# A change to a kernel

A Trainium2 kernel in raw Bass. Each change is traced through the code before it is run; then its result is given, and at the end why.

## The inputs

The reference program's inputs, by name, type and shape:

~~~text
L0_attn_x: float32 [2, 1024, 128]
L0_attn_wq: float32 [128, 128]
L0_attn_bq: float32 [128]
L0_attn_wk: float32 [128, 128]
L0_attn_bk: float32 [128]
L0_attn_wv: float32 [128, 128]
L0_attn_bv: float32 [128]
L0_attn_wo: float32 [128, 128]
L0_attn_bo: float32 [128]
L0_ffn_w1_w: float32 [512, 128]
L0_ffn_w1_s: float32 [512]
L0_ffn_w2_w: float32 [512, 128]
L0_ffn_w2_s: float32 [512]
L0_ffn_h1_w: float32 [512, 512]
L0_ffn_h1_s: float32 [512]
L0_ffn_h2_w: float32 [512, 512]
L0_ffn_h2_s: float32 [512]
L0_ffn_w3_w: float32 [128, 512]
L0_ffn_w3_s: float32 [128]
~~~

## The kernel

This version passes the check below. Parts that the changes do not touch are left out, as marked.

~~~python
from contextlib import ExitStack
import concourse.bass as bass
from concourse import mybir
ALU = mybir.AluOpType
ACT = mybir.ActivationFunctionType
AX = mybir.AxisListType
F32 = mybir.dt.float32
BF16 = mybir.dt.bfloat16
P = 128
B, L, D = 2, 1024, 128
H, DH = 16, 8
HID = 512
TOK = B * L
SCALE = 1.0 / H ** 0.5
EPS = 1e-5
C = 512
NC_ = TOK // C
HG = 4
NG = H // HG
G_ALL = B * NG
QC = L // C
U_ALL = G_ALL * QC
KT = L // P
PARTS = 3
ROWS = DH * PARTS * PARTS
MROWS = ROWS + PARTS
QT = C // P
TURNS = HG * QT
LEAD = 7
TSTEP = 5
PER = 4
STEPS = PER * KT
ITERS = U_ALL // PER
LOAD_INC = [16 * (PARTS + 1), 16 * PARTS]
STORE_INC = 16 * PARTS
MROW_INC = 16
MT = HID // P
TILES = C // P
ST_BANK = [0, 1, 7, 1]
MAX_BANK, PV_BANK, T_BANK = 2, 6, 7
JOB_BANKS = [0, 1, 6, 7]
WO_BANK, X1T_BANK, INEXACT_BANK = [2, 3, 6, 7], [5, 4, 6, 7], 4
GATE_BANK, GELU_BANK, W3_BANK = 0, 4, 0
SLICE = {"w1": 0, "w2": 1, "h1": 2, "h2": 2 + MT, "w3": 2 + 2 * MT}
SLICES = 3 + 2 * MT
WINDOWS = (2, 3, 4, 2)
FLAGGED = 8
ORDER = [("gate", 0), ("gate", 1), ("h1", 0), ("h1", 1), ("gate", 2), ("gate", 3)]
ORDER += [("h1", c) for c in (2, 3)] + [("h2", c) for c in range(NC_)]
RING = 4
MOVES = [(0, 0, 8), (1, 0, 6), (1, 6, 7), (1, 7, 8)]
MOVED = [16 * HG * NG, 16 * HG * (NG - 1), 16 * HG, 16 * HG]
PIECES = [(3, 0, 2), (3, 2, 4)]
DVE_JOBS = [0, 1, 3]
JOBS = [("k", 0), ("k", 1), ("q", 0), ("q", 1), ("k", 2), ("k", 3), ("q", 2), ("q", 3)]
def build(nc, xT, x, wqT, wkT, wvT, woT, bq, bk, bv, bo, w1T, w2T, h1T, h2T, w3T,
          w1s, w2s, h1s, h2s, w3s, k_dram, q_dram, den_dram, out):
    with ExitStack() as ctx:
        def sb(name, shape, dt=F32):
            return ctx.enter_context(nc.sbuf_tensor(name, shape, dt))
        def sem(name):
            return ctx.enter_context(nc.semaphore(name))
        xT_sb = sb("xT_sb", [P, TOK])
        xres = sb("xres", [P, TOK // P, D])
        wq_sb, wk_sb, wv_sb = (sb(f"w{n}_sb", [P, D]) for n in "qkv")
        wo_sb = wq_sb
        w_sb = sb("w_sb", [P, SLICES, HID])
        w_first = sb("w_first", [P, SLICES, HID], BF16)
        w_more = w_sb[:, :, :].rearrange("p n c -> p (n c)").bitcast(BF16)\
            .rearrange("p (n a c) -> p n a c", a=2, c=HID)
        w_left = sb("w_left", [P, HID])
        bq_sb, bk_sb = sb("bq_sb", [P, 1]), sb("bk_sb", [P, 1])
        bv_bc, bo_bc, s3_bc = (sb(n, [P, D]) for n in ("bv_bc", "bo_bc", "s3_bc"))
        s_sb = {n: sb(f"{n}_sb", [P, MT]) for n in ("w1s", "w2s", "h1s", "h2s")}
        ident, ident_bf = sb("ident", [P, P]), sb("ident_bf", [P, P], BF16)
        arena = [sb(f"arena{n}", [P, PARTS * MT * TOK], BF16) for n in range(2)]
        hid = [a[:, :].rearrange("p (i m t) -> p i m t", i=PARTS, m=MT) for a in arena]
        qk = arena[0][:, 0:4 * HG * L]
        qx = qk[:, 0:2 * HG * L].rearrange("p (s c h t) -> p s c h t", s=2, c=QC, h=HG)
        kx = qk[:, 2 * HG * L:4 * HG * L].rearrange("p (s h t) -> p s h t", s=2, h=HG)
        proj = arena[0][:, 4 * HG * L:].bitcast(F32).rearrange("p (n c) -> p n c", c=C)
        attn = arena[1][:, 0:2 * U_ALL * C].bitcast(F32).rearrange("p (u c) -> p u c", c=C)
        probs = arena[1][:, 2 * U_ALL * C:].bitcast(F32).rearrange("p (s h c) -> p s h c", s=2, h=HG)
        prt = sb("prt", [P, 2 * PARTS * TOK], BF16)
        part = {n: prt[:, a * PARTS * TOK:(a + 1) * PARTS * TOK].rearrange("p (i t) -> p i t", i=PARTS)
                for a, n in enumerate("qk")}
        den = prt[:, 0:2 * TOK].bitcast(F32)
        x1T = prt[:, 2 * TOK:5 * TOK].rearrange("p (i t) -> p i t", i=PARTS)
        gate = prt[:, 5 * TOK:6 * TOK].bitcast(F32).rearrange("p (s c) -> p s c", s=2)
        attn_c = xT_sb
        den_c = [sb(f"den_c{n}", [P, 16 * k]) for n, k in enumerate((8, 6, 1, 1))]
        v_sb = sb("v_sb", [P, G_ALL, KT, HG * DH])
        v_pad = sb("v_pad", [P, 2, KT, HG, 32])
        negmax = sb("negmax", [P, 2, TURNS])
        zeros = sb("zeros", [P, TURNS])
        mrest = sb("mrest", [P, TURNS])
        mpart = sb("mpart", [P, 2, P // TURNS, TURNS], BF16)
        mT = sb("mT", [P, 2, P], BF16)
        x1 = v_sb[:, :, :, :].rearrange("p g k e -> p (g k e)").rearrange("p (t d) -> p t d", d=D)
        hf = sb("hf", [P, RING, C])
        nonzero = hf[:, :, :].rearrange("p n c -> p (n c)").bitcast(BF16)\
            .rearrange("p (n c) -> p n c", c=HID)
        ones = sb("ones", [P, 1], BF16)
        inexact = sb("inexact", [1, 1], mybir.dt.int32)
        z = sb("z", [P, 2, TILES, D])
        xr = z[:, :, :, :].rearrange("p s t d -> p s (t d)")
        any_more = sb("any_more", [1, 1])
        warmed = sb("warmed", [P, 1])
        stats, mv = sb("stats", [P, TILES, 6]), sb("mv", [P, 2, TILES, 2])
        veps, rstd, power = sb("veps", [P, 2, TILES]), sb("rstd", [P, 2, TILES]), sb("power", [P, TILES])
        ps = ctx.enter_context(nc.psum_tensor("ps", [P, 8, C], F32))
        ps_t = ps[:, T_BANK, :].bitcast(BF16)[:, 0:P]
        in_x = [sem(f"in_x{c}") for c in range(NC_)]
        in_k, in_q, in_v = sem("in_k"), sem("in_q"), sem("in_v")
        in_bk, in_bq = sem("in_bk"), sem("in_bq")
        in_mid = sem("in_mid")
        in_ffn = sem("in_ffn")
        zeros_set = sem("zeros_set")
        rows_set = sem("rows_set")
        ones_set = sem("ones_set")
        ident_ready = sem("ident_ready")
        job_done = sem("job_done")
        v_proj = sem("v_proj")
        proj_ready = sem("proj_ready")
        split_act = sem("split_act")
        split_dve = sem("split_dve")
        split_q0 = sem("split_q0")
        split_pool = sem("split_pool")
        v_ready = sem("v_ready")
        k_out = [sem(f"k_out{b}") for b in range(B)]
        q_out = [sem(f"q_out{c}") for c in range(NC_)]
        rows_in = [[sem(f"rows_in{s}{c}") for c in range(QC)] for s in range(2)]
        v_staged = sem("v_staged")
        max_scores = sem("max_scores")
        max_taken = sem("max_taken")
        msplit_step = sem("msplit_step")
        max_split = sem("max_split")
        max_turned = sem("max_turned")
        max_copied = sem("max_copied")
        mrow_in = [sem(f"mrow_in{s}") for s in range(2)]
        scores = sem("scores")
        exp_done = sem("exp_done")
        pv_done = sem("pv_done")
        unit_out = sem("unit_out")
        moved = [sem(f"moved{n}") for n in range(len(MOVES))]
        den_in = [sem(f"den_in{n}") for n in range(len(MOVES))]
        den_ready = sem("den_ready")
        den_out = sem("den_out")
        den_back = [sem(f"den_back{n}") for n in range(len(MOVES))]
        xres_ready = sem("xres_ready")
        in_w = sem("in_w")
        w_step = sem("w_step")
        flagged = sem("flagged")
        counted = sem("counted")
        inexact_set = sem("inexact_set")
        chunk_normed = sem("chunk_normed")
        wo_done = sem("wo_done")
        z_step = sem("z_step")
        z_ready = sem("z_ready")
        stats_ready = sem("stats_ready")
        var_ready = sem("var_ready")
        pow_step = sem("pow_step")
        rstd_ready = sem("rstd_ready")
        x1_ready = sem("x1_ready")
        x1_turned = sem("x1_turned")
        x1_split = sem("x1_split")
        x1T_ready = sem("x1T_ready")
        tile_mm = sem("tile_mm")
        tile_act = sem("tile_act")
        gated = sem("gated")
        part1 = sem("part1")
        left1 = sem("left1")
        part2 = sem("part2")
        hid_ready = sem("hid_ready")
        last_step = sem("last_step")
        last_ready = sem("last_ready")
        w3_done = sem("w3_done")
        out_ready = sem("out_ready")
        out_in = sem("out_in")
        block = ctx.enter_context(nc.Block())
        @block.sync
        def _(sp):
            xT_c = xT.rearrange("p (c t) -> c p t", c=NC_)
            sp.dma_start(xT_sb[:, 0:C], xT_c[0]).then_inc(in_x[0], 16)
            sp.dma_start(bk_sb[:], bk).then_inc(in_bk, 16)
            sp.dma_start(xT_sb[:, C:2 * C], xT_c[1]).then_inc(in_x[1], 16)
            sp.dma_start(bq_sb[:], bq).then_inc(in_bq, 16)
            sp.dma_start(wv_sb[:], wvT).then_inc(in_v, 16)
            for c in range(2, NC_):
                sp.dma_start(xT_sb[:, c * C:(c + 1) * C], xT_c[c]).then_inc(in_x[c], 16)
            sp.dma_start(bv_bc[:], bv.partition_broadcast(P)).then_inc(in_v, 16)
            def store_k(b, i):
                sp.dma_start(k_dram[i, :, b * NG:(b + 1) * NG].rearrange("d g h t -> (g h) d t"),
                             part["k"][:, i, b * L:(b + 1) * L]).then_inc(k_out[b], 16)
            def store_q(c, i):
                b, qc = c // QC, c % QC
                sp.dma_start(q_dram[i, :, qc, b * NG:(b + 1) * NG].rearrange("d g h t -> (g h) d t"),
                             part["q"][:, i, c * C:(c + 1) * C]).then_inc(q_out[c], 16)
            def load_k(g, slot):
                src = k_dram[:, :, bass.ds(g, 1)].rearrange("j d o h t -> o (j d) (h t)")
                sp.dma_start(kx[0:ROWS, slot].rearrange("r h t -> r (h t)"),
                             src.broadcast_to([PARTS, PARTS * DH, HG * L])).then_inc(rows_in[slot][0], 16)
            def load_q(g, slot, qc):
                for i in range(PARTS):
                    r = slice(DH * PARTS * i, DH * PARTS * (i + 1))
                    src = q_dram[i, :, qc, bass.ds(g, 1)].rearrange("d o h t -> o d (h t)")
                    sp.dma_start(qx[r, slot, qc].rearrange("r h t -> r (h t)"),
                                 src.broadcast_to([PARTS, DH, HG * C])).then_inc(rows_in[slot][qc], 16)
            def load_rows(g, slot):
                load_k(g, slot)
                load_q(g, slot, 0)
                load_q(g, slot, 1)
            def load_max(i, w):
                slot, qc = w // QC % 2, w % QC
                sp.wait_ge(max_copied, i * PER + w + 1)
                sp.dma_start(qx[ROWS:MROWS, slot, qc, :, :].rearrange("i h t -> i (h t)"),
                             mT[0:PARTS * TURNS, w % 2, :]).then_inc(mrow_in[w % 2], 16)
            sp.wait_ge(rows_set, 1)
            for i in range(PARTS):
                if i == 0:
                    sp.wait_ge(split_act, 2)
                else:
                    sp.wait_ge(split_dve, 4 + i)
                store_k(0, i)
            for i in range(PARTS):
                if i > 0:
                    sp.wait_ge(split_q0, 1 + i)
                else:
                    sp.wait_ge(split_act, 3)
                store_q(0, i)
            sp.wait_ge(k_out[0], STORE_INC)
            load_k(0, 0)
            sp.wait_ge(q_out[0], STORE_INC)
            load_q(0, 0, 0)
            sp.wait_ge(split_dve, 3 * 3)
            for i in range(PARTS):
                store_q(1, i)
            sp.wait_ge(q_out[1], STORE_INC)
            load_q(0, 0, 1)
            sp.wait_ge(rows_set, 2)
            load_rows(1, 1)
            load_max(0, 0)
            sp.wait_ge(split_pool, 2 * 3)
            for i in range(PARTS):
                store_k(1, i)
            for c in range(QC):
                sp.wait_ge(split_pool, (3 + c) * 3)
                for i in range(PARTS):
                    store_q(QC + c, i)
            sp.wait_ge(k_out[1], STORE_INC)
            for c in (2, 3):
                sp.wait_ge(q_out[c], STORE_INC)
            for dst, src in ((w_sb[:, SLICE["w1"], :], w1T), (w_sb[:, SLICE["w2"], :], w2T),
                             (w_sb[:, SLICE["h1"]:SLICE["h1"] + MT, :], h1T.rearrange("(k p) o -> p k o", p=P)),
                             (w_sb[:, SLICE["h2"]:SLICE["h2"] + MT, :], h2T.rearrange("(k p) o -> p k o", p=P)),
                             (w_sb[:, SLICE["w3"], :].rearrange("p (k o) -> p k o", k=MT),
                              w3T.rearrange("(k p) o -> p k o", p=P))):
                sp.dma_start(dst, src).then_inc(in_w, 16)
            with sp.Fori(0, ITERS - 1) as i:
                load_max(i, 1)
                load_max(i, 2)
                sp.wait_ge(scores, i * (STEPS * HG) + STEPS * HG // 2)
                load_rows(i * 2 + 2, 0)
                load_max(i, 3)
                load_max(i, 4)
                sp.wait_ge(scores, i * (STEPS * HG) + STEPS * HG)
                load_rows(i * 2 + 3, 1)
            sp.dma_start(xres[:], x.rearrange("(t p) d -> p t d", p=P)).then_inc(in_mid, 16)
            sp.dma_start(bo_bc[:], bo.partition_broadcast(P)).then_inc(in_mid, 16)
            sp.dma_start(wo_sb[:], woT).then_inc(in_mid, 16)
            for dst, src in ((s3_bc[:], w3s.partition_broadcast(P)),
                             (s_sb["w1s"][:], w1s), (s_sb["w2s"][:], w2s),
                             (s_sb["h1s"][:], h1s), (s_sb["h2s"][:], h2s)):
                sp.dma_start(dst, src).then_inc(in_ffn, 16)
            def gather(n):
                b, u0, u1 = MOVES[n]
                sp.wait_ge(unit_out, b * 8 + u1)
                for j in range(HG):
                    row = attn[32 * j + DH:32 * j + DH + 1, b * 8 + u0:b * 8 + u1, :]
                    sp.dma_start(den_c[n][32 * j:32 * j + 32, :],
                                 row.rearrange("o u c -> o (u c)").rearrange("o (x y) -> o x y", x=32))\
                      .then_inc(den_in[n], 16)
            def spread(n):
                b, u0, u1 = MOVES[n]
                sp.wait_ge(den_ready, n + 1)
                g0, g1 = u0 // QC, (u1 + QC - 1) // QC
                t0, t1 = (0, L) if u1 - u0 >= QC else (u0 % QC * C, u0 % QC * C + C)
                dram = den_dram[b, :, g0:g1, t0:t1]
                sp.dma_start(dram, den_c[n][:, :]).then_inc(den_out, 16)
                sp.wait_ge(den_out, 16 * n + 16)
                for g in range(g0, g1):
                    sp.dma_start(den[g * HG * DH:(g + 1) * HG * DH, b * L + t0:b * L + t1],
                                 dram[:, g - g0].unsqueeze(1).broadcast_to([HG, DH, t1 - t0]))\
                      .then_inc(den_back[n], 16)
            def move(n):
                b, u0, u1 = MOVES[n]
                sp.wait_ge(unit_out, b * 8 + u1)
                for g in range(u0 // QC, (u1 + QC - 1) // QC):
                    q0, q1 = max(u0, g * QC), min(u1, g * QC + QC)
                    for j in range(HG):
                        sp.dma_start(attn_c[(g * HG + j) * DH:(g * HG + j + 1) * DH,
                                            b * L + (q0 - g * QC) * C:b * L + (q1 - g * QC) * C],
                                     attn[32 * j:32 * j + DH, b * 8 + q0:b * 8 + q1, :]
                                     .rearrange("d u c -> d (u c)")).then_inc(moved[n], 16)
            load_max(ITERS - 1, 1)
            gather(0)
            move(0)
            load_max(ITERS - 1, 2)
            spread(0)
            load_max(ITERS - 1, 3)
            gather(1)
            move(1)
            spread(1)
            gather(2)
            move(2)
            spread(2)
            gather(3)
            move(3)
            spread(3)
            out_t = out.rearrange("(t p) d -> p t d", p=P)
            def store(n, c, t0, t1):
                sp.wait_ge(out_ready, n + 1)
                at = bass.ds(c * TILES + t0, t1 - t0)
                sp.dma_start(out_t[:, at, :], xres[:, at, :]).then_inc(out_in, 16)
            with sp.Fori(0, NC_ - 1) as c:
                store(c, c, 0, TILES)
            for n, (c, t0, t1) in enumerate(PIECES):
                store(n + NC_ - 1, c, t0, t1)
            sp.wait_ge(out_in, 16 * (NC_ - 1 + len(PIECES)))
        @block.scalar
        def _(act):
            act.dma_start(wk_sb[:], wkT).then_inc(in_k, 16)
            act.dma_start(wq_sb[:], wqT).then_inc(in_q, 16)
            def warm(func):
                nc.scalar.activation(warmed[:], zeros[:, 0:1], func)
# ... lines 336 to 338 left out
            for n, (name, c) in enumerate(JOBS):
# ... lines 340 to 345 left out
                nc.scalar.activation(part[name][:, 0, c * C:(c + 1) * C], proj[:, n, :],
                                     ACT.Copy).then_inc(split_act, 1)
            def exps(i, k, heads=range(HG)):
                for h in heads:
                    act.wait_ge(scores, i * (STEPS * HG) + k * HG + h + 1)
                    nc.scalar.activation(probs[:, k % 2, h, :], ps[:, ST_BANK[h], :], ACT.Exp,
                                         scale=SCALE).then_inc(exp_done, 1)
            attn_flat = arena[1][:, 0:2 * U_ALL * C].bitcast(F32)
            def copy_max(i, w):
                act.wait_ge(max_turned, i * PER + w + 1)
                nc.scalar.activation(mT[:, w % 2, :], ps_t, ACT.Copy).then_inc(max_copied, 1)
            def units(i, last):
                for k in range(STEPS):
                    if not (last and k == STEPS - 1):
                        exps(i, k + 1, (0, 1, 2))
                    if k % KT == KT - 1:
                        act.wait_ge(pv_done, i * STEPS + k + 1)
                        nc.scalar.activation(attn_flat[:, bass.ds(i * (PER * C) + k // KT * C, C)],
                                             ps[:, PV_BANK, :], ACT.Copy).then_inc(unit_out, 1)
                    if not (last and k == STEPS - 1):
                        exps(i, k + 1, (3,))
                    if k % KT == TSTEP and not (last and k // KT == PER - 1):
                        copy_max(i, k // KT + 1)
            copy_max(0, 0)
            exps(0, 0)
            with act.Fori(0, ITERS - 1) as i:
                units(i, False)
            units(ITERS - 1, True)
            def first(order, name, c, m):
                at = order * MT + m
                act.wait_ge(tile_mm, at + 1)
                if name == "gate":
                    if c > 0 or m >= 2:
                        act.wait_ge(gated, c * MT + m - 1)
                    nc.scalar.activation(gate[:, m % 2, :], ps[:, GATE_BANK + 2 * (m % 2), :], ACT.Silu,
                                         scale=s_sb["w1s"][:, m:m + 1]).then_inc(tile_act, 1)
                else:
                    act.wait_ge(hid_ready, at - RING + 1)
                    nc.scalar.activation(hf[:, m % RING, :], ps[:, GELU_BANK + m % 2, :], ACT.Gelu,
                                         scale=s_sb[name + "s"][:, m:m + 1]).then_inc(tile_act, 1)
            def second(order, name, c, m):
                if name == "gate":
                    act.wait_ge(gated, c * MT + m + 1)
                else:
                    act.wait_ge(tile_act, order * MT + m + 1)
                nc.scalar.activation(hid[name == "h1"][:, 0, m, bass.ds(c * C, C)], hf[:, m % RING, :],
                                     ACT.Copy).then_inc(part1, 1)
            def third(order, name, c, m):
                act.wait_ge(left1, order * MT + m + 1)
                nc.scalar.activation(hid[name == "h1"][:, 1, m, bass.ds(c * C, C)], hf[:, m % RING, :],
                                     ACT.Copy).then_inc(part2, 1)
            def steps(tiles, arena_from=None):
                for n in range(len(tiles) + 2):
                    if n < len(tiles):
                        if n == arena_from:
                            for k in range(len(MOVES)):
                                act.wait_ge(moved[k], MOVED[k])
                                act.wait_ge(den_in[k], 64)
                        first(*tiles[n])
                    if 0 <= n - 1 < len(tiles):
                        second(*tiles[n - 1])
                    if n >= 2:
                        third(*tiles[n - 2])
                    if n + 1 < len(tiles) and tiles[n + 1][1] != tiles[n][1]:
                        warm(ACT.Silu if tiles[n + 1][1] == "gate" else ACT.Gelu)
            warm(ACT.Silu)
            act.wait_ge(in_ffn, 80)
            steps([(order, name, c, m) for order, (name, c) in enumerate(ORDER[0:6]) for m in range(MT)],
                  ORDER.index(("h1", 0)) * MT)
            warm(ACT.Gelu)
            with act.Fori(2, NC_) as c:
                steps([(c + 4, "h1", c, m) for m in range(MT)])
            with act.Fori(0, NC_ - 1) as c:
                steps([(c + 8, "h2", c, m) for m in range(MT)])
            last = (len(ORDER) - 1, "h2", NC_ - 1)
            for m in range(MT):
                first(*last, m)
                second(*last, m)
                if m > 0:
                    third(*last, m - 1)
        @block.gpsimd
        def _(pool):
            nc.gpsimd.memset(zeros[:], 0.0).then_inc(zeros_set, 1)
            nc.gpsimd.memset(ones[:], 1.0).then_inc(ones_set, 1)
            none = zeros[:, 0:1].broadcast_to([P, C])
            def split(n, steps, done):
                name, c = JOBS[n]
                at = slice(c * C, (c + 1) * C)
                pool.wait_ge(split_act, n + 1)
                nc.gpsimd.tensor_tensor(proj[:, n, :], proj[:, n, :], part[name][:, 0, at],
                                        ALU.subtract).then_inc(steps, 1)
                pool.wait_ge(steps, done + 1)
                nc.gpsimd.tensor_tensor(part[name][:, 1, at], proj[:, n, :], none, ALU.add).then_inc(steps, 1)
                pool.wait_ge(steps, done + 2)
                nc.gpsimd.tensor_tensor(part[name][:, 2, at], proj[:, n, :], part[name][:, 1, at],
                                        ALU.subtract).then_inc(steps, 1)
            nc.gpsimd.memset(ident[:], 1.0).then_inc(ident_ready, 1)
            pool.wait_ge(ident_ready, 1)
            nc.gpsimd.affine_select(out=ident[:], in_=ident[:], compare_op=ALU.is_equal, fill=0.0, base=0,
                                    pattern=[[-1, P]], channel_multiplier=1).then_inc(ident_ready, 1)
            pool.wait_ge(ident_ready, 2)
            nc.gpsimd.tensor_copy(ident_bf[:], ident[:]).then_inc(ident_ready, 1)
            split(2, split_q0, 0)
            nc.gpsimd.memset(power[:], -0.5).then_inc(ones_set, 1)
            nc.gpsimd.memset(v_pad[:], 1.0).then_inc(ones_set, 1)
            nc.gpsimd.memset(mpart[:], 0.0).then_inc(ones_set, 1)
            pool.wait_ge(ones_set, 4)
            def stage_v(g, slot):
                nc.gpsimd.tensor_copy(
                    v_pad[:, slot, :, :, 0:DH],
                    v_sb[:, :, :, :].rearrange("p g k (h d) -> p (g k) h d", h=HG)[:, bass.ds(g * KT, KT), :, :]
                ).then_inc(v_staged, 1)
            def split_max(i, w):
                m, parts = negmax[:, w % 2, :], mpart[:, w % 2, :, :]
                done = i * (3 * PER) + 3 * w
                pool.wait_ge(max_taken, i * (PER * TURNS) + w * TURNS + TURNS)
                nc.gpsimd.tensor_tensor(parts[:, 0, :], m, zeros[:], ALU.add).then_inc(msplit_step, 1)
                pool.wait_ge(msplit_step, done + 1)
                nc.gpsimd.tensor_tensor(mrest[:], m, parts[:, 0, :], ALU.subtract).then_inc(msplit_step, 1)
                pool.wait_ge(msplit_step, done + 2)
                nc.gpsimd.tensor_tensor(parts[:, 1, :], mrest[:], zeros[:], ALU.add)\
                  .then_inc(msplit_step, 1)
                pool.wait_ge(msplit_step, done + 3)
                nc.gpsimd.tensor_tensor(parts[:, 2, :], mrest[:], parts[:, 1, :], ALU.subtract)\
                  .then_inc(max_split, 1)
            split(4, split_pool, 0)
            split(5, split_pool, 3)
            pool.wait_ge(v_ready, 2)
            stage_v(0, 0)
            stage_v(1, 1)
            split_max(0, 0)
            split(6, split_pool, 6)
            split(7, split_pool, 9)
            pool.wait_ge(v_ready, NC_)
            def split_w(n):
                w, first, second, third = w_sb[:, n, :], w_first[:, n, :], w_more[:, n, 0, :], w_more[:, n, 1, :]
                nc.gpsimd.tensor_tensor(first, w, none, ALU.add).then_inc(w_step, 1)
                pool.wait_ge(w_step, n * 4 + 1)
                nc.gpsimd.tensor_tensor(w_left[:], w, first, ALU.subtract).then_inc(w_step, 1)
                pool.wait_ge(w_step, n * 4 + 2)
                nc.gpsimd.tensor_tensor(second, w_left[:], none, ALU.add).then_inc(w_step, 1)
                pool.wait_ge(w_step, n * 4 + 3)
                nc.gpsimd.tensor_tensor(third, w_left[:], second, ALU.subtract).then_inc(w_step, 1)
                pool.wait_ge(w_step, n * 4 + 4)
            with pool.Fori(0, ITERS - 1) as i:
                split_max(i, 1)
                split_max(i, 2)
                pool.wait_ge(pv_done, i * STEPS + STEPS // 2)
                stage_v(i * 2 + 2, 0)
                split_max(i, 3)
                split_max(i, 4)
                pool.wait_ge(pv_done, i * STEPS + STEPS)
                stage_v(i * 2 + 3, 1)
            def rstds(n, slot, k):
                pool.wait_ge(var_ready, n + 1)
                nc.gpsimd.tensor_scalar(veps[:, slot, 0:k], mv[:, slot, 0:k, 1], EPS, None, ALU.add)\
                  .then_inc(pow_step, 1)
                pool.wait_ge(pow_step, n + 1)
                nc.gpsimd.tensor_tensor(rstd[:, slot, 0:k], veps[:, slot, 0:k], power[:, 0:k], ALU.pow)\
                  .then_inc(rstd_ready, 1)
            def third_x1(c):
                pool.wait_ge(x1_split, 3 * c + 3)
                nc.gpsimd.tensor_tensor(x1T[:, 2, c * C:(c + 1) * C], xr[:, c % 2, :],
                                        x1T[:, 1, c * C:(c + 1) * C], ALU.subtract).then_inc(x1T_ready, 1)
            def thirds(order, name, c, tiles=MT):
                dst = hid[name == "h1"]
                for m in range(tiles):
                    pool.wait_ge(part2, order * MT + m + 1)
                    nc.gpsimd.tensor_tensor(dst[:, 2, m, bass.ds(c * C, C)], hf[:, m % RING, :],
                                            dst[:, 1, m, bass.ds(c * C, C)], ALU.subtract)\
                      .then_inc(hid_ready, 1)
            pool.wait_ge(in_w, 80)
            for w in range(PER):
                if w > 0:
                    split_max(ITERS - 1, w)
                if w == 1:
                    pool.wait_ge(in_mid, 48)
                    nc.gpsimd.tensor_tensor(xres[:], xres[:],
                                            bo_bc[:, :].unsqueeze(1).broadcast_to([P, TOK // P, D]),
                                            ALU.add).then_inc(xres_ready, 1)
                for n in range(sum(WINDOWS[0:w]), sum(WINDOWS[0:w + 1])):
                    split_w(n)
            for c in (0, 1):
                rstds(c, c % 2, TILES)
            for c in (0, 1):
                third_x1(c)
            thirds(0, "gate", 0)
            thirds(1, "gate", 1)
            for c in (2, 3):
                rstds(c, c % 2, TILES)
            thirds(2, "h1", 0)
            third_x1(2)
            third_x1(3)
            thirds(3, "h1", 1)
            thirds(4, "gate", 2)
            thirds(5, "gate", 3)
            with pool.Fori(2, NC_) as c:
                thirds(c + 4, "h1", c)
            thirds(8, "h2", 0)
            for c in range(1, NC_):
                thirds(c + 8, "h2", c, MT if c < NC_ - 1 else MT - 1)
                rstds(c + (NC_ - 1), (c - 1) % 2, TILES)
            for n, (c, t0, t1) in enumerate(PIECES):
                rstds(n + 2 * NC_ - 1, 1 - n, t1 - t0)
        @block.vector
        def _(dve):
            nc.vector.memset(kx[64:MROWS, 0, :, :], 1.0).then_inc(rows_set, 1)
            def split(n):
                name, c = JOBS[n]
                at = slice(c * C, (c + 1) * C)
                done = 3 * DVE_JOBS.index(n)
                dve.wait_ge(split_act, n + 1)
                nc.vector.tensor_tensor(proj[:, n, :], proj[:, n, :], part[name][:, 0, at],
                                        ALU.subtract).then_inc(split_dve, 1)
                dve.wait_ge(split_dve, done + 1)
                nc.vector.tensor_copy(part[name][:, 1, at], proj[:, n, :]).then_inc(split_dve, 1)
                dve.wait_ge(split_dve, done + 2)
                nc.vector.tensor_tensor(part[name][:, 2, at], proj[:, n, :], part[name][:, 1, at],
                                        ALU.subtract).then_inc(split_dve, 1)
            for n in DVE_JOBS:
                split(n)
            nc.vector.memset(kx[64:MROWS, 1, :, :], 1.0).then_inc(rows_set, 1)
            dve.wait_ge(in_v, 32)
            for c in range(NC_):
                dve.wait_ge(v_proj, c + 1)
                b, k0 = c // (NC_ // B), (c % (NC_ // B)) * TILES
                nc.vector.tensor_tensor(
                    v_sb[:, b * NG:(b + 1) * NG, k0:k0 + TILES, :],
                    ps[:, MAX_BANK + c, :].rearrange("p (t g e) -> p g t e", t=TILES, g=NG),
                    bv_bc[:, :].rearrange("p (g e) -> p g e", g=NG).unsqueeze(2)
                    .broadcast_to([P, NG, TILES, HG * DH]),
                    ALU.add).then_inc(v_ready, 1)
            def turn(i, t):
                dve.wait_ge(max_scores, i * (PER * TURNS) + t + 1)
                if t % TURNS == 0 and t >= 2 * TURNS:
                    dve.wait_ge(max_split, i * PER + t // TURNS - 1)
                bank = MAX_BANK + 2 * (t % 2)
                nc.vector.tensor_reduce(negmax[:, t // TURNS % 2, t % TURNS:t % TURNS + 1],
                                        ps[:, bank:bank + 2, :], AX.XY, ALU.max, negate=True)\
                  .then_inc(max_taken, 1)
            for t in range(TURNS + LEAD):
                turn(0, t)
            with dve.Fori(0, ITERS - 1) as i:
                for k in range(STEPS):
                    turn(i, TURNS + LEAD + 2 * k)
                    turn(i, TURNS + LEAD + 2 * k + 1)
            def invert(n):
                dve.wait_ge(den_in[n], 64)
                nc.vector.reciprocal(den_c[n][:], den_c[n][:]).then_inc(den_ready, 1)
            def norm(c):
                if c == 0:
                    dve.wait_ge(den_back[0], 16 * NG)
                    dve.wait_ge(moved[0], MOVED[0])
                if c == QC:
                    dve.wait_ge(den_back[1], 16 * (NG - 1))
                    dve.wait_ge(moved[1], MOVED[1])
                if c >= QC:
                    dve.wait_ge(den_back[c], 16)
                    dve.wait_ge(moved[c], MOVED[c])
                at = slice(c * C, (c + 1) * C)
                nc.vector.tensor_tensor(attn_c[:, at], attn_c[:, at], den[:, at], ALU.mult)\
                  .then_inc(chunk_normed, 1)
            def flag(n0, n1):
                dve.wait_ge(w_step, 4 * n1)
                nc.vector.tensor_scalar(nonzero[:, 0:n1 - n0, :], w_more[:, n0:n1, 0, :], 0.0, None,
                                        ALU.not_equal).then_inc(flagged, 1)
            def statistics(n, slot, psum, add, scaled=False):
                tiles = add.shape[1]
                zc = z[:, slot, 0:tiles]
                psum = psum.rearrange("p (t d) -> p t d", t=tiles)
                if scaled:
                    nc.vector.tensor_tensor(zc, psum, s3_bc[:, :].unsqueeze(1).broadcast_to([P, tiles, D]),
                                            ALU.mult).then_inc(z_step, 1)
                    dve.wait_ge(z_step, n - (NC_ - 1))
                nc.vector.tensor_tensor(zc, zc if scaled else psum, add, ALU.add).then_inc(z_ready, 1)
                dve.wait_ge(z_ready, n + 1)
                for t in range(tiles):
                    ins = nc.vector.bn_stats(stats[:, t, :], zc[:, t, :])
                ins.then_inc(stats_ready, 1)
                dve.wait_ge(stats_ready, n + 1)
                for t in range(tiles):
                    ins = nc.vector.bn_aggr(mv[:, slot, t, :], stats[:, t, :])
                ins.then_inc(var_ready, 1)
            def normalize(n, slot, dst):
                dve.wait_ge(rstd_ready, n + 1)
                for t in range(dst.shape[1]):
                    ins = nc.vector.tensor_scalar(dst[:, t, :], z[:, slot, t, :], mv[:, slot, t, 0:1],
                                                  rstd[:, slot, t:t + 1], ALU.subtract, ALU.mult)
                return ins
            def first_stats(c):
                dve.wait_ge(wo_done, c + 1)
                if c == 0:
                    dve.wait_ge(xres_ready, 1)
                if c >= 2:
                    dve.wait_ge(x1T_ready, c - 1)
                statistics(c, c % 2, ps[:, WO_BANK[c], :], xres[:, c * TILES:(c + 1) * TILES, :])
            def first_apply(c):
                if c == 0:
                    dve.wait_ge(v_staged, G_ALL)
                normalize(c, c % 2, x1[:, c * TILES:(c + 1) * TILES, :]).then_inc(x1_ready, 1)
            def split_x1(c):
                at = slice(c * C, (c + 1) * C)
                bank = ps[:, X1T_BANK[c], :]
                dve.wait_ge(x1_turned, c + 1)
                nc.vector.tensor_copy(x1T[:, 0, at], bank).then_inc(x1_split, 1)
                dve.wait_ge(x1_split, 3 * c + 1)
                nc.vector.tensor_tensor(xr[:, c % 2, :], bank, x1T[:, 0, at], ALU.subtract)\
                  .then_inc(x1_split, 1)
                dve.wait_ge(x1_split, 3 * c + 2)
                nc.vector.tensor_copy(x1T[:, 1, at], xr[:, c % 2, :]).then_inc(x1_split, 1)
            def gate_tile(order, c, m):
                at = order * MT + m
                dve.wait_ge(tile_act, at + 1)
                if order > 0:
                    dve.wait_ge(hid_ready, at - RING + 1)
                nc.vector.scalar_tensor_tensor(
                    out=hf[:, m % RING, :], in0=ps[:, GATE_BANK + 2 * (m % 2) + 1, :],
                    scalar=s_sb["w2s"][:, m:m + 1], in1=gate[:, m % 2, :],
                    op0=ALU.mult, op1=ALU.mult).then_inc(gated, 1)
            def leave(order, name, c, m):
                dve.wait_ge(part1, order * MT + m + 1)
                nc.vector.tensor_tensor(hf[:, m % RING, :], hf[:, m % RING, :],
                                        hid[name == "h1"][:, 0, m, bass.ds(c * C, C)], ALU.subtract)\
                  .then_inc(left1, 1)
            def steps(chunks, between={}):
                tiles = [(order, name, c, m) for order, name, c in chunks for m in range(MT)]
                for n in range(len(tiles) + 1):
                    if n < len(tiles):
                        order, name, c, m = tiles[n]
                        if name == "gate":
                            gate_tile(order, c, m)
                    if n > 0:
                        leave(*tiles[n - 1])
                    if n in between:
                        between[n]()
# ... lines 681 to 695 left out
            dve.wait_ge(counted, 2)
            nc.vector.tensor_reduce(any_more[:], ps[0:1, INEXACT_BANK, :], AX.X, ALU.max)\
              .then_inc(flagged, 1)
            dve.wait_ge(flagged, 3)
            nc.vector.tensor_scalar(inexact[:], any_more[:], 0.0, None, ALU.is_gt).then_inc(inexact_set, 1)
            first_apply(1)
            split_x1(0)
# ... lines 703 to 719 left out
            def last_stats(n):
                c, t0, t1, bank, slot = pieces[n]
                dve.wait_ge(w3_done, n + 1)
                statistics(n + NC_, slot, ps[:, bank, 0:(t1 - t0) * P],
                           x1[:, c * TILES + t0:c * TILES + t1, :], True)
            def last_apply(n):
                c, t0, t1, bank, slot = pieces[n]
                normalize(n + NC_, slot, xres[:, c * TILES + t0:c * TILES + t1, :]).then_inc(out_ready, 1)
# ... lines 728 to 734 left out
            dve.wait_ge(left1, len(ORDER) * MT)
            nc.vector.tensor_copy(hid[0][:, 1, MT - 1, at], hf[:, (MT - 1) % RING, :]).then_inc(last_step, 1)
            dve.wait_ge(last_step, 1)
            nc.vector.tensor_tensor(hid[0][:, 2, MT - 1, at], hf[:, (MT - 1) % RING, :],
                                    hid[0][:, 1, MT - 1, at], ALU.subtract).then_inc(last_ready, 1)
            last_stats(2)
# ... lines 741 to 747 left out
        def _(pe):
# ... lines 749 to 767 left out
            def turn(i, t, half):
# ... lines 769 to 775 left out
                ins = nc.tensor.matmul(ps[:, MAX_BANK + 2 * (t % 2) + half, :],
                                       qx[0:ROWS, slot, qc, h, q * P:(q + 1) * P],
                                       kx[0:ROWS, slot, h, half * C:(half + 1) * C], start=True, stop=True)
                if half == 1:
                    ins.then_inc(max_scores, 1)
            def turn_max(i, w):
                pe.wait_ge(max_split, i * PER + w + 1)
                if w > 0:
                    pe.wait_ge(exp_done, i * (STEPS * HG) + ((w - 1) * KT + TSTEP + 1) * HG + 3)
                nc.tensor.transpose(ps_t, mpart[:, w % 2, :, :].rearrange("p i t -> p (i t)"), ident_bf[:])\
                  .then_inc(max_turned, 1)
            def score(i, k, h, last=False):
                w, kt = k // KT, k % KT
                slot, qc = w // QC % 2, w % QC
                if k > 0 or h == 3:
                    pe.wait_ge(exp_done, i * (STEPS * HG) + k * HG + (1 - HG, 0, 3 - HG, 2)[h])
                if h == 2 and kt == TSTEP + 2 and not (last and w == PER - 1):
                    pe.wait_ge(max_copied, i * PER + w + 2)
                if kt == 0 and h == 0:
                    pe.wait_ge(mrow_in[w % 2], i * (PER // 2 * MROW_INC) + (w // 2 + 1) * MROW_INC)
                nc.tensor.matmul(ps[:, ST_BANK[h], :], kx[0:MROWS, slot, h, kt * P:(kt + 1) * P],
                                 qx[0:MROWS, slot, qc, h, :], start=True, stop=True)\
                  .then_inc(scores, 1)
            def product(i, k):
                w, kt = k // KT, k % KT
                if kt == 0 and w % QC == 0:
                    pe.wait_ge(v_staged, i * (PER // QC) + w // QC + 1)
                pe.wait_ge(exp_done, i * (STEPS * HG) + k * HG + HG)
                for h in range(HG):
                    ins = nc.tensor.matmul(ps[32 * h:32 * h + 32, PV_BANK, :], v_pad[:, w // QC, kt, h, :],
                                           probs[:, k % 2, h, :], start=(kt == 0), stop=(kt == KT - 1),
                                           tile_position=(0, 32 * h))
                ins.then_inc(pv_done, 1)
            pe.wait_ge(v_ready, NC_)
            def busy(n):
                for _ in range(n):
                    nc.tensor.matmul(ps[:, PV_BANK, :], part["k"][:, 0, 0:P], part["k"][:, 0, 0:C],
                                     start=True, stop=True)
# ... lines 814 to 830 left out
            def out_proj(c):
                pe.wait_ge(chunk_normed, c + 1)
                if c == 0:
                    pe.wait_ge(in_mid, 48)
                    pe.wait_ge(max_taken, U_ALL * TURNS)
                if c == 2:
                    pe.wait_ge(unit_out, U_ALL)
                for t in range(TILES):
                    at = slice(c * C + t * P, c * C + (t + 1) * P)
                    ins = nc.tensor.matmul(ps[:, WO_BANK[c], t * P:(t + 1) * P], attn_c[:, at], wo_sb[:],
                                           start=True, stop=True)
                ins.then_inc(wo_done, 1)
            def turn_x1(c):
                pe.wait_ge(x1_ready, c + 1)
                if X1T_BANK[c] == INEXACT_BANK:
                    pe.wait_ge(inexact_set, 1)
                for t in range(TILES):
                    ins = nc.tensor.transpose(ps[:, X1T_BANK[c], t * P:(t + 1) * P],
                                              x1[:, c * TILES + t, :], ident[:])
                ins.then_inc(x1_turned, 1)
            def count(n0, n1):
                pe.wait_ge(flagged, 1 if n0 == 0 else 2)
                for n in range(n0, n1):
                    ins = nc.tensor.matmul(ps[0:1, INEXACT_BANK, :], ones[:], nonzero[:, n - n0, :],
                                           start=(n == 0), stop=(n == SLICES - 1))
                ins.then_inc(counted, 1)
            BEHIND = {STEPS - 9: (out_proj, 0), STEPS - 8: (out_proj, 1),
# ... lines 858 to 888 left out
                def product(a, j, k, start, stop):
                    stationary, moving = operands(a, j, k)
                    return nc.tensor.matmul(dst, stationary, moving, start=start, stop=stop)
# ... lines 892 to 901 left out
            def weight(a, n, cols):
                return w_first[:, n, cols] if a == 0 else w_more[:, n, a - 1, cols]
            def gate_tile(c, m):
                if c > 0 or m >= 2:
                    pe.wait_ge(gated, c * MT + m - 1)
                cols, at = slice(m * P, (m + 1) * P), slice(c * C, (c + 1) * C)
                for n, name in enumerate(("w1", "w2")):
                    ins = product_sum(ps[:, GATE_BANK + 2 * (m % 2) + n, :], 1,
                                      lambda a, j, k: (weight(a, SLICE[name], cols), x1T[:, j, at]))
                ins.then_inc(tile_mm, 1)
            def gelu_tile(order, name, c, m):
                cols, src = slice(m * P, (m + 1) * P), hid[name == "h2"]
                pe.wait_ge(tile_act, order * MT + m - 1)
                product_sum(ps[:, GELU_BANK + m % 2, :], MT,
                            lambda a, j, k: (weight(a, SLICE[name] + k, cols), src[:, j, k, bass.ds(c * C, C)]))\
                    .then_inc(tile_mm, 1)
# ... lines 918 to 936 left out
            def h2_chunk(c):
                pe.wait_ge(hid_ready, c * MT + 5 * MT)
                for m in range(MT):
                    gelu_tile(c + 8, "h2", c, m)
            def w3_products(c, bank, t0, t1):
                pe.wait_ge(hid_ready, min((c + 9) * MT, len(ORDER) * MT - 1))
                for t in range(t0, t1):
                    at = slice(c * C + t * P, c * C + (t + 1) * P)
                    ins = product_sum(ps[:, bank, (t - t0) * P:(t - t0 + 1) * P], MT,
                                      lambda a, j, k: (hid[0][:, j, k, at],
                                                       weight(a, SLICE["w3"], slice(k * D, (k + 1) * D))))
                ins.then_inc(w3_done, 1)
# ... lines 949 to 957 left out
def kernel(L0_attn_x, L0_attn_wq, L0_attn_bq, L0_attn_wk, L0_attn_bk, L0_attn_wv, L0_attn_bv,
# ... lines 959 to 963 left out
    def columns(v, n):
        return np.ascontiguousarray(np.asarray(v).reshape(n, -1).T)
    def turned(w):
        return np.ascontiguousarray(np.asarray(w).T)
# ... lines 968 to 981 left out
    args = {n: nc.dram_tensor(f"in_{n}", a.shape, F32, kind="ExternalInput").ap() for n, a in arrays.items()}
    k_dram = nc.dram_tensor("parts_k", (PARTS, DH, G_ALL, HG, L), BF16, kind="Internal").ap()
    q_dram = nc.dram_tensor("parts_q", (PARTS, DH, QC, G_ALL, HG, C), BF16, kind="Internal").ap()
    den_dram = nc.dram_tensor("den", (B, HG, NG, L), F32, kind="Internal").ap()
    out = nc.dram_tensor("out", (TOK, D), F32, kind="ExternalOutput").ap()
# ... lines 987 to 990 left out
~~~

## The check

Each version is built for the chip and then run in the instruction-level simulator with its race detector on. The run must end, and the outputs must be finite and agree with the reference within bounds. A version can fail by a data race, a semaphore race, a deadlock, NaN or inf, wrong values, a read of memory that it has not written, or a refusal by the build. The simulator fills memory that was never written with NaN and refuses most reads of bytes that still belong to an earlier tile. The race detector takes semaphore waits and drains, with what follows from them, as order. Queue order serves between TensorE's matmuls and transposes, except in the row-tile case below; on another engine it does not order a compute instruction's write after an earlier compute instruction's read, whatever the distance. It also counts as data races, when nothing orders them, two engines on one PSUM bank and 32-partition quadrant, reads included; two matmuls from different row tiles of one tiling mode into one bank and quadrant; and two Pool instructions in which different Q7 cores both read or both write the same 16 partitions, the cores being counted from each operand's start partition. A wait on an engine's compute instruction covers its earlier compute instructions. Most reads of SBUF or PSUM bytes last written under another tensor's name are refused, padding included.

## Change 1, to the kernel above

~~~diff
--- before.py
+++ after.py
@@ -51,7 +51,7 @@
 MOVES = [(0, 0, 8), (1, 0, 6), (1, 6, 7), (1, 7, 8)]
 MOVED = [16 * HG * NG, 16 * HG * (NG - 1), 16 * HG, 16 * HG]
 PIECES = [(3, 0, 2), (3, 2, 4)]
-DVE_JOBS = [0, 1, 3]
+DVE_JOBS = [0, 1, 2]
 JOBS = [("k", 0), ("k", 1), ("q", 0), ("q", 1), ("k", 2), ("k", 3), ("q", 2), ("q", 3)]
 def build(nc, xT, x, wqT, wkT, wvT, woT, bq, bk, bv, bo, w1T, w2T, h1T, h2T, w3T,
           w1s, w2s, h1s, h2s, w3s, k_dram, q_dram, den_dram, out):
@@ -124,7 +124,7 @@
         proj_ready = sem("proj_ready")
         split_act = sem("split_act")
         split_dve = sem("split_dve")
-        split_q0 = sem("split_q0")
+        split_q1 = sem("split_q1")
         split_pool = sem("split_pool")
         v_ready = sem("v_ready")
         k_out = [sem(f"k_out{b}") for b in range(B)]
@@ -223,16 +223,16 @@
                     sp.wait_ge(split_dve, 4 + i)
                 store_k(0, i)
             for i in range(PARTS):
-                if i > 0:
-                    sp.wait_ge(split_q0, 1 + i)
+                if i == 0:
+                    sp.wait_ge(split_act, 3)
                 else:
-                    sp.wait_ge(split_act, 3)
+                    sp.wait_ge(split_dve, 7 + i)
                 store_q(0, i)
             sp.wait_ge(k_out[0], STORE_INC)
             load_k(0, 0)
             sp.wait_ge(q_out[0], STORE_INC)
             load_q(0, 0, 0)
-            sp.wait_ge(split_dve, 3 * 3)
+            sp.wait_ge(split_q1, 3)
             for i in range(PARTS):
                 store_q(1, i)
             sp.wait_ge(q_out[1], STORE_INC)
@@ -445,7 +445,10 @@
                                     pattern=[[-1, P]], channel_multiplier=1).then_inc(ident_ready, 1)
             pool.wait_ge(ident_ready, 2)
             nc.gpsimd.tensor_copy(ident_bf[:], ident[:]).then_inc(ident_ready, 1)
-            split(2, split_q0, 0)
+            split(3, split_q1, 0)
+            pool.wait_ge(split_q1, 3)
+            nc.gpsimd.memset(kx[64:MROWS, 1, :, :], 1.0).then_inc(rows_set, 1)
+            pool.wait_ge(rows_set, 2)
             nc.gpsimd.memset(power[:], -0.5).then_inc(ones_set, 1)
             nc.gpsimd.memset(v_pad[:], 1.0).then_inc(ones_set, 1)
             nc.gpsimd.memset(mpart[:], 0.0).then_inc(ones_set, 1)
@@ -564,7 +567,6 @@
                                         ALU.subtract).then_inc(split_dve, 1)
             for n in DVE_JOBS:
                 split(n)
-            nc.vector.memset(kx[64:MROWS, 1, :, :], 1.0).then_inc(rows_set, 1)
             dve.wait_ge(in_v, 32)
             for c in range(NC_):
                 dve.wait_ge(v_proj, c + 1)
~~~

### Trace

1. The hunks in order.
   - `DVE_JOBS = [0, 1, 2]`: VectorE now splits q chunk 0 (JOBS[2]) instead of q chunk 1 (JOBS[3]).
   - Semaphore `split_q0` is renamed `split_q1`.
   - SP, before `store_q(0, i)`: i=0 waits `split_act` 3, and i=1,2 wait `split_dve` 8, 9.
   - SP, before `store_q(1, i)`: the wait is `split_q1` 3 instead of `split_dve` 9.
   - Pool: `split(3, split_q1, 0)`, a wait on `split_q1` 3, a memset of `kx[64:MROWS, 1]` incrementing `rows_set`, then a wait on `rows_set` 2.
   - VectorE: its memset of `kx[64:MROWS, 1]` goes.

2. Split counts on VectorE. `done = 3 * DVE_JOBS.index(n)` gives 0, 3, 6 for jobs 0, 1, 2. Job 1 ends with `split_dve` 4, 5, 6 and job 2 with 7, 8, 9. `store_k(0, 1)` waits 4+1=5, the second part of k chunk 1, and `store_k(0, 2)` waits 6. Both cover chunk 0 through the engine's earlier instructions. `store_q(0, 1)` waits 8, which is `part["q"][:, 1, 0:512]`, and `store_q(0, 2)` waits 9. The numbers agree with the writers.

3. Does q chunk 1 lose the wait for its first part? `store_q(1, 0)` reads the bytes of `part["q"][:, 0, 512:1024]` that ACT wrote with `split_act` 4. SP waits `split_q1` 3. Pool's split(3) begins with `pool.wait_ge(split_act, 4)`, so the order reaches SP through Pool. Parts 1 and 2 are Pool's steps 2 and 3. The line `sp.wait_ge(split_q1, 3)` closes this.

4. Pool's split(3) itself. Step 1 writes `proj[:, 3, :]` in place after ACT's read of it, under `split_act` 4. Step 2 waits `split_q1` 1, and step 3 waits 2. These are 128-partition SBUF operands of the same shapes as the former split(2), and no PSUM operand appears. The next split(4) uses `split_pool` from 0 and touches `proj[:, 4, :]`, so it shares no bytes.

5. The new Pool memset. `MROWS` is 72+3=75, so it writes partitions 64 to 74 of slot 1, in bf16 SBUF. Cores are counted from the start partition, so core 0 writes partitions 64 to 79 here, whereas core 4 writes them in a full-height instruction. Before it stands `pool.wait_ge(split_q1, 3)`, which covers every earlier Pool instruction. The Trainium skill's GPSIMD page says consecutive Pool instructions are no barrier between Q7 cores. After it stands `pool.wait_ge(rows_set, 2)`, before `memset(power[:])`. Two increments exist in total, so value 2 needs this memset to have ended. Both neighbours are fenced.

6. Can `rows_set` 2 hang Pool? VectorE's first instruction gives one increment without waiting for anything, and Pool's own memset gives the other. SP's early loads and the printed ACT code for jobs 0 to 3 show no wait on Pool that would hold back `split_act` 4. The printed code shows no cycle.

7. Readers of slot 1. `load_rows(1, 1)` writes `kx[0:72, 1]`, overlapping the memset on partitions 64 to 71, and follows `sp.wait_ge(rows_set, 2)`. That value needs both memsets. Rows 72 to 74 are read by PE's score after `load_max` and the row loads, all issued after that wait. The ones are therefore written and ordered.

8. The other wait on `rows_set` is SP's `sp.wait_ge(rows_set, 1)`, before the first `store_k(0, 0)`. Who can raise the value to 1? Formerly both increments came from VectorE memsets in one stream, slot 0 at its start and slot 1 after nine split instructions that wait on one another. The first was always the slot 0 memset. Now VectorE gives one increment and Pool the other.

9. Is Pool's increment ordered after VectorE's? Before Pool's memset stand `ident_ready` (Pool's own), `split_act` 4 (from ACT) and `split_q1` (Pool's own). None is incremented by VectorE. ACT's part of the chain is the four jobs, fed by the projections. Some of their lines (340 to 345, and PE's 749 to 767) are left out. VectorE's printed increments before this point are only `rows_set` and `split_dve`. The projections have no visible use for the split, since each job has its own `proj[:, n, :]`, or for the ones in `kx`, since `proj` and `kx` are disjoint ranges of `arena[0]`. No printed line carries an order from VectorE's memset to Pool's.

10. Is Pool's increment ordered after SP's wait? What Pool needs from SP is x chunks 0 and 1 and the biases. Those DMAs are issued before `sp.wait_ge(rows_set, 1)`. Everything SP issues after the wait is stores and loads of parts, none of which feeds jobs 0 to 3. On a schedule with VectorE late, Pool's memset of slot 1 can meet the wait for 1. On the usual schedule VectorE's increment arrives first, but Pool's remains unordered with the wait.

11. Does it also harm data? The wait for 1 protects `load_k(0, 0)`, which writes `kx[0:72, 0]` over the slot 0 memset. SP later waits `split_dve` 5 before `store_k(0, 1)`. A wait on an instruction of VectorE covers its earlier ones, the first memset included. The bytes of slot 0 are therefore still ordered, and no data race or wrong value follows. The ambiguous wait remains: different increments can meet it.

12. Remaining places. `proj[:, 3, :]` and `part["q"]` chunk 1 are overwritten much later by `hid[0]` and `x1T`. Pool's split precedes `store_q(1, ...)`, whose completion SP awaits with `q_out[1]` before `load_q(0, 0, 1)`. PE's scores and the rest follow that load. The later Pool wait on `ones_set` 4 counts four Pool memsets (ones, power, v_pad, mpart), unchanged, since the new memset increments `rows_set`.

13. Weighing. The split counts, the core fencing, the contents of slot 1 and progress all close. What does not close is `sp.wait_ge(rows_set, 1)`, with unordered increments from VectorE and Pool on one semaphore. It depends on no rare schedule if the detector judges by order rather than by arrival. The one doubt is a left-out ACT or PE wait that would tie Pool behind VectorE's first memset. The forecast is a semaphore race on `rows_set`.

Verdict before the run: it fails with a semaphore race (chance of passing: 10 in 100).

### Result

The version failed with a semaphore race.

~~~text
SemaphoreRace: Pool (I-1665) increments semaphore 112:rows_set from 1 to 2 and is not ordered after SP (I-61)'s wait for it >= 1, which can be met by DVE (I-2130) (incremented it to 1) and also by this update: on hardware the wait may pass after either.
~~~

## Trying a fix

Steps 8 to 10 found it: I-61 is SP's `sp.wait_ge(rows_set, 1)`, I-2130 VectorE's memset of slot 0, and I-1665 Pool's new memset of slot 1. Pool's increment from 1 to 2 must follow VectorE's increment, so Pool needs a wait for 1 before its memset.

~~~diff
--- before.py
+++ after.py
@@ -448,4 +448,5 @@
             split(3, split_q1, 0)
             pool.wait_ge(split_q1, 3)
+            pool.wait_ge(rows_set, 1)
             nc.gpsimd.memset(kx[64:MROWS, 1, :, :], 1.0).then_inc(rows_set, 1)
             pool.wait_ge(rows_set, 2)
~~~

Pool's increment now follows its own wait for 1, which only VectorE's increment can meet. It is thus ordered after the increment that SP's wait counts, and is safe for that wait. VectorE's memset is its first instruction and waits for nothing, so no cycle arises, and every count stays. The remaining risk is a second fault that the first message hid, perhaps around the moved memset of slot 1 or in left-out lines; none shows in the printed code. Chance of passing: 90 in 100.

The patched version passed the check.

The pass confirms that ordering Pool's increment behind VectorE's cures the race; the patched version was not run on a chip. Pool's memset now waits for VectorE's, but Pool already waited for both increments right after it. "Pool needs a wait for 1" is too strong: a semaphore for each slot would also separate the increments, without tying Pool to VectorE.

## Why change 1 failed

The deciding rule is the message's, with its complement: an increment that a wait did not count is safe when it is ordered after that wait, or after the increments that the wait counted.

In the passing kernel both memsets stood on VectorE, the second behind the first in one stream, so the slot 0 memset alone could supply the first count.

By the code a chip would likely keep its data, for the reason in step 11. This is not run on a chip.

The trace in hindsight. The forecast was right, by the real cause. Steps 8 to 10 decided it, and step 11 rightly kept the data intact.

Step 12 is false in part: "overwritten much later by `hid[0]` and `x1T`". `x1T` spans 2 to 5 TOK of `prt` and `part["q"]` spans 3 to 6, so its third part lies under `gate`, at 5 to 6 TOK.

Two details are also false. Step 8 has the nine splits "wait on one another", but `split_dve` waits stand only inside each job; between jobs, and before the old memset, only VectorE's queue order serves. Step 10 says SP issues only "stores and loads of parts" after the wait, but it also issues the loads of the later weights, `xres` and more. None of these feeds jobs 0 to 3, so its conclusion holds. Step 5 is loose where it has core 0 write partitions 64 to 79: those are the core's share, but the memset ends at partition 74.

Steps 6 and 9 leaned on left-out ACT and PE lines. The message settles step 9's doubt: no hidden wait gave the order that was missing. The pass of the patched version settles the doubt of step 6, since Pool there still needs `split_act` 4 before its memset and `rows_set` 2 after it.

To carry over. When one of several increments of a shared semaphore moves to another engine, check each wait below the total: each increment that the wait does not count, moved or not, is safe when it is ordered after that wait, or after the increments meant to meet it as in the passing kernel; here Pool's was ordered after neither, even though the data was protected by another semaphore.
